# Four graph network layers over a dense 8192-node adjacency matrix

A Trainium2 kernel in raw Bass, and a series of changes to it. Each change is traced through the code, then its result is given.

The kernel makes six passes over 1024 by 1024 blocks of the adjacency matrix, eight row blocks to a pass. Row 0 and row 7 are unrolled with Python integers, and rows 1 to 6 run in a `Fori` with the row in a register. The sync engine loads tiles, the scalar and vector engines split or square them, the pool engine stages columns of `h`, and the tensor engine accumulates into `one_acc` and `two_acc`. The work that finishes a row (`take`, `middle`, `end`, `linear`, the transposes) is interleaved with the first body of the next row, except that the tensor engine issues its share for row 7 at the end of the pass. Counting semaphores carry all order between engines, for instance `used`, `split`, `acc_taken_act`, `acc_taken_dve`, `tall_half` and `h_ready`.

## The inputs

The reference program's inputs, by name, type and shape:

~~~text
x: float32 [8192, 64]
adj: float32 [8192, 8192]
L0_gnn_u: float32 [8192, 64]
L1_gnn_W: float32 [64, 128]
L2_gnn_t: float32 [1]
L3_gnn_W0: float32 [64, 64]
L3_gnn_b0: float32 [64]
L3_gnn_W1: float32 [64, 64]
L3_gnn_b1: float32 [64]
L3_gnn_W2: float32 [64, 64]
L3_gnn_b2: float32 [64]
~~~

## The kernel

This version passes the check below.

~~~python
from contextlib import ExitStack
import concourse.bass as bass
from concourse import mybir
P = 128
N = 8192
D = 64
TILES = N // P
BT = 8
BLOCK = BT * P
BLOCKS = N // BLOCK
ST = 4
CHUNK = 512
PASSES = 6
LINEAR = {2: 0, 4: 1, 5: 2, 6: 3}
NORM = {1: 0, 2: 1, 3: 2}
DIRECT = (3, 7)
SPLIT = [k for k in range(BT) if k not in DIRECT]
KEEP_FROM = 0.1
KEEP_SCALE = 1.0 / 0.9
EPS = 1e-5
TURN_H_AT, PE_AT = 0, 2
TAKE_AT, MIDDLE_AT, END_AT = 3, 4, 5
ALU = mybir.AluOpType
ACT = mybir.ActivationFunctionType
AX = mybir.AxisListType.X
F32 = mybir.dt.float32
F32R = mybir.dt.float32r
def bodies_before(s, r):
    if s == 1:
        return BLOCKS * r
    return BLOCKS * BLOCKS + (s - 2) * (BLOCKS * (BLOCKS + 1) // 2) + r * (r + 1) // 2
def squares_before(s, r):
    if s == 3:
        return r * (r - 1) // 2
    return BLOCKS * (BLOCKS - 1) // 2 + (s - 4) * (BLOCKS * (BLOCKS + 1) // 2) + r * (r + 1) // 2
def square_splits_before(s, r):
    return (s - 4) * (BLOCKS * (BLOCKS + 1) // 2) + r * (r + 1) // 2
def static(r):
    return isinstance(r, int)
def in_register(eng, value, top=1 << 14):
    if static(value):
        return value
    return eng.snap(eng.to_reg(value), donate=True, min_val=0, max_val=top)
def place(eng, s, r):
    return r if s % 2 else in_register(eng, BLOCKS - 1 - r, BLOCKS - 1)
def row_blocks(eng, row):
    row(0, 0)
    with eng.Fori(0, BLOCKS // 2 - 1) as i:
        row(eng.snap(2 * i + 1), 1)
        row(eng.snap(2 * i + 2), 0)
    row(BLOCKS - 1, 1)
class Body:
    def __init__(self, s, g, b, c, rb, jb, j, paired, corner):
        self.s, self.rb, self.jb, self.j, self.paired, self.corner = s, rb, jb, j, paired, corner
        self.loaded = g
        self.squared = b
        self.split = c
def bodies(eng, s, r, run):
    g = bodies_before(s, r)
    b = squares_before(s, r) if s >= 3 else 0
    c = square_splits_before(s, r) if s >= 4 else 0
    g, b, c = [v if static(v) else eng.snap(v) for v in (g, b, c)]
    rb = place(eng, s, r)
    run(Body(s, g, b, c, rb, rb, r, False, True))
    if s == 1 and not (static(r) and r == BLOCKS - 1):
        with eng.Fori(r + 1, BLOCKS) as j:
            run(Body(s, (BLOCKS - 1) * r + j, 0, 0, rb, j, j, False, False))
    if not (static(r) and r == 0):
        with eng.Fori(0, r) as j:
            jb = place(eng, s, j)
            run(Body(s, (BLOCKS - 1) * r + BLOCKS + j if s == 1 else g + 1 + j,
                     b + j if s == 3 else b + 1 + j, c + 1 + j, rb, jb, j, s < PASSES, False))
def half(s):
    return slice(0, D) if s % 2 else slice(D, 2 * D)
def build(nc, x_d, adj_d, u_d, w2_d, wl_d, eye_d, out_d):
    with ExitStack() as ctx:
        def sb(name, shape, dt=F32):
            return ctx.enter_context(nc.sbuf_tensor(name, shape, dt))
        def sem(name):
            return ctx.enter_context(nc.semaphore(name))
        adj = sb("adj", [P, BT, BLOCK])
        hi = sb("hi", [P, BT, BLOCK], F32R)
        lo = sb("lo", [P, BT, BLOCK], F32R)
        h = sb("h", [P, TILES, 2 * D])
        x = sb("x", [P, TILES, D])
        partial = sb("partial", [P, N])
        stat_two = sb("stat_two", [P, ST, 2, P], F32R)
        stat_one = sb("stat_one", [P, ST, 2, P], F32R)
        stat_raw = sb("stat_raw", [P, ST, P])
        tall = sb("tall", [P, BLOCK])
        lhs = sb("lhs", [P, BLOCK])
        w2 = sb("w2", [P, D])
        wl = sb("wl", [D + 1, 3, D])
        eye = sb("eye", [P, P])
        ones = sb("ones", [P, P], F32R)
        zeros = sb("zeros", [P, P], F32R)
        xc = sb("xc", [P, BT, D])
        xsq = sb("xsq", [P, BT, D])
        degree_sum = lhs[0:D, :]
        rsum, mneg, vsum, var, std, r0, nt, rstd = [
            sb(name, [P, BT]) for name in ("rsum", "mneg", "vsum", "var", "std", "r0", "nt", "rstd")]
        ps = ctx.enter_context(nc.psum_tensor("ps", [P, 8 * CHUNK], F32))
        acc = [ps[:, 0:BLOCK], ps[:, BLOCK:2 * BLOCK]]
        one_acc, two_acc = acc
        degree = ps[:, 2 * BLOCK:3 * BLOCK]
        lin = ps[:, 2 * BLOCK:2 * BLOCK + CHUNK]
        turned = ps[:, 3 * BLOCK:4 * BLOCK]
        adj_loaded = [sem(f"adj_loaded{k}") for k in range(BT)]
        x_loaded = sem("x_loaded")
        u_loaded = sem("u_loaded")
        weights_loaded = sem("weights_loaded")
        used = sem("used")
        copied = sem("copied")
        split = sem("split")
        squared = sem("squared")
        square_hi = sem("square_hi")
        square_split = sem("square_split")
        staged = sem("staged")
        stage_step = sem("stage_step")
        acc_taken_act = sem("acc_taken_act")
        acc_taken_dve = sem("acc_taken_dve")
        tall_half = sem("tall_half")
        tall_ready = sem("tall_ready")
        h_copied = sem("h_copied")
        h_turned = sem("h_turned")
        tall_turned = sem("tall_turned")
        lhs_ready = sem("lhs_ready")
        lin_done = sem("lin_done")
        h_ready = sem("h_ready")
        degree_ready = sem("degree_ready")
        var_ready = sem("var_ready")
        std_ready = sem("std_ready")
        step = sem("step")
        out_ready = sem("out_ready")
        stored = sem("stored")
        def row_done(s, r):
            return BT * bodies_before(s, r + 1) + BT
        def cols(rb):
            return bass.ds(rb * BLOCK, BLOCK)
        def before(s, r):
            if static(r) and r == 0:
                return (s - 1, BLOCKS - 1, 1)
            return (s, r - 1, None)
        block = ctx.enter_context(nc.Block())
        @block.sync
        def _(sp):
            def load(o):
                for k in range(BT):
                    tile = in_register(sp, o.rb * TILES + o.jb * BT + k, BLOCKS * TILES - 1)
                    free = BT * o.loaded + k + 1
                    if o.s <= 2:
                        sp.wait_ge(split, free)
                    elif o.s == 3 or o.s == 4 and static(o.j) and o.j == 0 and o.corner or k in DIRECT:
                        sp.wait_ge(used, free)
                    else:
                        sp.wait_ge(square_split, len(SPLIT) * o.split + SPLIT.index(k) + 1)
                    sp.dma_start(adj[:, k, :], adj_d[tile]).then_inc(adj_loaded[k], 16)
            for s in range(1, PASSES + 1):
                row_blocks(sp, lambda r, parity, s=s: bodies(sp, s, r, load))
        @block.gpsimd
        def _(pool):
            def stage(o):
                s, own = o.s, half(o.s)
                pool.sem_clear(stage_step)
                if s == 1 and not o.paired:
                    if static(o.rb) and o.rb == 0:
                        pool.wait_ge(h_ready, o.j + 1)
                elif o.corner and static(o.j) and o.j == 0:
                    pool.wait_ge(h_ready, BLOCKS * s)
                elif o.paired:
                    pool.wait_ge(h_ready, BLOCKS * s + o.j + 1)
                steps = 0
                for k in range(BT):
                    pool.wait_ge(used, BT * o.loaded + BT - ST + k + 1)
                    tile = h[:, bass.ds(o.jb * BT + k, 1), :].rearrange("p a c -> p (a c)")
                    if s >= 4 and k in DIRECT:
                        nc.gpsimd.tensor_copy(stat_raw[:, k % ST, :] if o.paired else stat_raw[:, k % ST, own],
                                              tile if o.paired else tile[:, own]).then_inc(staged, 1)
                        continue
                    if s == 3:
                        src, a, b = tile[:, own], stat_two[:, k % ST, 0, 0:D], stat_two[:, k % ST, 0, D:2 * D]
                    elif o.paired:
                        src, a, b = tile, stat_two[:, k % ST, 0, :], stat_two[:, k % ST, 1, :]
                    else:
                        src, a, b = tile[:, own], stat_one[:, k % ST, 0, own], stat_one[:, k % ST, 1, own]
                    nc.gpsimd.tensor_copy(a, src).then_inc(stage_step, 1)
                    steps += 1
                    if s == 3 and o.paired:
                        nc.gpsimd.tensor_copy(stat_raw[:, k % ST, :], tile).then_inc(stage_step, 1)
                        steps += 1
                    pool.wait_ge(stage_step, steps)
                    nc.gpsimd.tensor_tensor(b, src, a.bitcast(F32), ALU.subtract).then_inc(staged, 1)
            def fill(half_tiles, value):
                nc.gpsimd.memset(half_tiles.bitcast(F32), value).then_inc(stage_step, 1)
            for s in range(1, PASSES + 1):
                if s in (1, 2, 5, 6):
                    pool.sem_clear(stage_step)
                    other = half(s + 1)
                    if s > 1:
                        pool.wait_ge(used, row_done(s - 1, BLOCKS - 1))
                    fill(stat_one[:, :, 0, other], 1.0 if s == 1 else 0.0)
                    fill(stat_one[:, :, 1, other], 0.0)
                    pool.wait_ge(stage_step, 2)
                row_blocks(pool, lambda r, parity, s=s: bodies(pool, s, r, stage))
            for r in range(BLOCKS):
                rb = place(pool, PASSES, r)
                pool.wait_ge(out_ready, r + 1)
                pool.dma_start(out_d[:, rb * BT:rb * BT + BT, :], x[:, rb * BT:rb * BT + BT, :]).then_inc(stored, 16)
            pool.wait_ge(stored, 16 * BLOCKS)
        @block.tensor
        def _(pe):
            def products(out, st, k, moving, start=False):
                for m in moving:
                    for c in range(0, BLOCK, CHUNK):
                        last = nc.tensor.matmul(out[:, c:c + CHUNK], st, m[:, k, c:c + CHUNK], start=start, stop=False,
                                                skip_group_check=True)
                    start = False
                return last
            def clear(out, whole):
                for c in range(0, BLOCK, P if whole else CHUNK):
                    nc.tensor.matmul(out[:, c:c + P], zeros[:, :], zeros[:, :], start=c % CHUNK == 0, stop=False,
                                     skip_group_check=True)
            def multiply(o, parity, steps):
                s, own = o.s, half(o.s)
                for k in range(BT):
                    pe.wait_ge(staged, BT * o.loaded + k + 1)
                    start = o.corner and k == 0
                    if s <= 3:
                        pe.wait_ge(split, BT * o.loaded + BT + k + 1)
                    elif k in DIRECT:
                        pe.wait_ge(squared, BT * o.squared + k + 1)
                    else:
                        pe.wait_ge(square_split, len(SPLIT) * o.split + len(SPLIT) + SPLIT.index(k) + 1)
                    if s == 3:
                        last = products(one_acc, stat_two[:, k % ST, 0, :], k, (hi, lo), start)
                        if o.paired:
                            pe.wait_ge(squared, BT * o.squared + k + 1)
                            last = products(two_acc, stat_raw[:, k % ST, :], k, (adj,))
                    elif s >= 4 and k in DIRECT:
                        if o.paired:
                            last = products(acc[parity], stat_raw[:, k % ST, :], k, (adj,))
                        else:
                            last = products(acc[parity][own, :], stat_raw[:, k % ST, own], k, (adj,))
                    else:
                        out = acc[parity] if s > 1 else two_acc if o.paired else one_acc
                        st = stat_two if o.paired else stat_one
                        products(out, st[:, k % ST, 0, :], k, (hi, lo), start)
                        last = products(out, st[:, k % ST, 1, :], k, (hi,))
                        if s == 1 and o.paired:
                            last = products(degree, ones[:, :], k, (hi, lo))
                    last.then_inc(used, 1)
                    for do in steps.get(k, ()):
                        do()
            def turn_h(r):
                pe.wait_ge(h_copied, r + 1)
                pe.wait_ge(tall_half, BLOCKS + r)
                for t in range(BT):
                    last = nc.tensor.transpose(turned[:, t * P:(t + 1) * P], lhs[:, t * P:(t + 1) * P], eye[:, :])
                last.then_inc(h_turned, 1)
            def turn_sums(s, r):
                if s == 1:
                    pe.wait_ge(tall_ready, r + 1)
                else:
                    pe.wait_ge(acc_taken_dve, 2 * BLOCKS + r + 1)
                    pe.wait_ge(tall_half, 2 * BLOCKS + r + 1)
                for t in range(BT):
                    last = nc.tensor.transpose(turned[:, t * P:(t + 1) * P], tall[:, t * P:(t + 1) * P], eye[:, :])
                last.then_inc(tall_turned, 1)
            def linear(s, r):
                w = w2[:, :] if s == 2 else wl[:, LINEAR[s] - 1, :]
                src = tall[:, :] if s == 2 else lhs[0:D + 1, :]
                if s > 2:
                    pe.wait_ge(acc_taken_dve, BLOCKS * (s - 1) + r + 1)
                else:
                    pe.wait_ge(lhs_ready, r + 1)
                    pe.wait_ge(tall_half, BLOCKS + r + 1)
                for t in range(BT):
                    last = nc.tensor.matmul(lin[:, t * D:(t + 1) * D], src[:, t * P:(t + 1) * P], w, start=True, stop=True)
                last.then_inc(lin_done, 1)
            def steps_behind(s, r):
                if s in (1, 3):
                    return {PE_AT: [lambda: turn_sums(s, r)]}
                if s == 2:
                    return {TURN_H_AT: [lambda: turn_h(r)], PE_AT: [lambda: linear(s, r)]}
                return {PE_AT: [lambda: linear(s, r)]}
            pe.wait_ge(used, BT)
            pe.wait_ge(split, BT)
            pe.wait_ge(weights_loaded, 48)
            for s in range(1, PASSES + 1):
                def row(r, parity, s=s):
                    first = static(r) and r == 0
                    rows = BLOCKS * (s - 1) + r
                    if s > 1 or not first:
                        ago = 0 if s in (1, 3) or first else 1
                        pe.wait_ge(acc_taken_dve, rows - ago)
                        if s not in (2, 3, PASSES) or first and s != 3:
                            pe.wait_ge(acc_taken_act, rows - ago - (BLOCKS if s > 2 else 0))
                        elif s == 3 and not first:
                            pe.wait_ge(acc_taken_act, BLOCKS + r)
                    if s in (1, 3):
                        clear(two_acc, first)
                    if s == 1:
                        clear(degree, first)
                    behind = {} if first else steps_behind(*before(s, r)[:2])
                    bodies(pe, s, r, lambda o: multiply(o, parity, behind if o.corner else {}))
                row_blocks(pe, row)
                for do in [do for _, dos in sorted(steps_behind(s, BLOCKS - 1).items()) for do in dos]:
                    do()
        @block.scalar
        def _(act):
            act.dma_start(x[:, :, :], x_d).then_inc(x_loaded, 16)
            act.dma_start(partial[:, 0:TILES * D].rearrange("p (t d) -> p t d", d=D), u_d).then_inc(u_loaded, 16)
            act.dma_start(w2[:, :], w2_d).then_inc(weights_loaded, 16)
            act.dma_start(wl[:, :, :], wl_d).then_inc(weights_loaded, 16)
            act.dma_start(eye[:, :], eye_d).then_inc(weights_loaded, 16)
            def root(n):
                act.wait_ge(var_ready, n + 1)
                nc.scalar.activation(std[:, :], var[:, :], ACT.Sqrt).then_inc(std_ready, 1)
            def square(o, k):
                nc.scalar.activation(adj[:, k, :], adj[:, k, :], ACT.Square).then_inc(squared, 1)
            def square_behind(o, k):
                act.wait_ge(split, BT * o.loaded + BT + k + 1)
                square(o, k)
            def prepare(o, steps):
                s = o.s
                if s == 1 and static(o.rb) and o.rb == 0:
                    root(o.j)
                for k in range(BT):
                    act.wait_ge(adj_loaded[k], 16 * o.loaded + 16)
                    if s <= 3:
                        act.wait_ge(used, BT * o.loaded + k + 1)
                        nc.scalar.activation(hi[:, k, :], adj[:, k, :], ACT.Copy).then_inc(copied, 1)
                        if s == 3 and o.paired and k >= 1:
                            square_behind(o, k - 1)
                    else:
                        square(o, k)
                    for do in steps.get(k, ()):
                        do()
                if s == 3 and o.paired:
                    square_behind(o, BT - 1)
            def take(s, r, parity):
                rb = place(act, s, r)
                done = in_register(act, row_done(s, r))
                to = partial[half(s + 1), cols(rb)]
                n = (BLOCKS if s == 2 else 2 * BLOCKS) + r
                if s == 2:
                    act.wait_ge(h_turned, r + 1)
                    nc.scalar.activation(tall[D:2 * D, :], turned[D:2 * D, :], ACT.Copy).then_inc(tall_half, 1)
                    return
                act.wait_ge(used, done)
                if s == 1:
                    nc.scalar.activation(tall[:, :], one_acc, ACT.Copy).then_inc(tall_half, 1)
                    nc.scalar.activation(to, two_acc[half(2), :], ACT.Copy).then_inc(acc_taken_act, 1)
                elif s == 3:
                    nc.scalar.activation(tall[D:2 * D, :], one_acc[D:2 * D, :], ACT.Copy).then_inc(tall_half, 1)
                    nc.scalar.activation(to, two_acc[half(4), :], ACT.Copy).then_inc(acc_taken_act, 1)
                elif s < PASSES:
                    nc.scalar.activation(to, acc[parity][half(s + 1), :], ACT.Copy).then_inc(acc_taken_act, 1)
            def copy_h(r):
                rb = place(act, 2, r)
                act.wait_ge(h_ready, 2 * BLOCKS)
                act.wait_ge(degree_ready, BLOCKS)
                act.wait_ge(tall_half, BLOCKS + r)
                nc.scalar.activation(lhs[:, :].rearrange("p (t c) -> p t c", t=BT), h[:, bass.ds(rb * BT, BT), :],
                                     ACT.Copy).then_inc(h_copied, 1)
            def steps_behind(s, r, parity):
                steps = {TAKE_AT: [lambda: take(s, r, parity)]}
                if s == 2:
                    steps[TURN_H_AT] = [lambda: copy_h(r)]
                if s in NORM:
                    steps[END_AT] = [lambda: root(BLOCKS * (1 + NORM[s]) + r)]
                return steps
            for s in range(1, PASSES + 1):
                def row(r, parity, s=s):
                    behind = {}
                    if s > 1 or not (static(r) and r == 0):
                        behind = steps_behind(*before(s, r)[:2], 1 - parity)
                    bodies(act, s, r, lambda o: prepare(o, behind if o.corner else {}))
                row_blocks(act, row)
        @block.vector
        def _(dve):
            count = [0]
            def begin():
                dve.sem_clear(step)
                count[0] = 0
            def link(ins):
                count[0] += 1
                ins.then_inc(step, 1)
                dve.wait_ge(step, count[0])
            def wide(v):
                return v[:, :].unsqueeze(2).broadcast_to([P, BT, D])
            def norm_begin(xb):
                link(nc.vector.tensor_reduce(rsum[:, :], xb, AX, ALU.add))
                link(nc.vector.tensor_scalar(mneg[:, :], rsum[:, :], -1.0 / D, None, ALU.mult))
                link(nc.vector.tensor_tensor(xc[:, :, :], xb, wide(mneg), ALU.add))
                link(nc.vector.tensor_tensor(xsq[:, :, :], xc[:, :, :], xc[:, :, :], ALU.mult))
                link(nc.vector.tensor_reduce(vsum[:, :], xsq[:, :, :], AX, ALU.add))
                nc.vector.tensor_scalar(var[:, :], vsum[:, :], 1.0 / D, EPS, ALU.mult, ALU.add).then_inc(var_ready, 1)
            def norm_end(n, hb, keep=None):
                dve.wait_ge(std_ready, n + 1)
                link(nc.vector.reciprocal(r0[:, :], std[:, :]))
                link(nc.vector.tensor_tensor(nt[:, :], r0[:, :], r0[:, :], ALU.mult))
                link(nc.vector.tensor_tensor(nt[:, :], nt[:, :], var[:, :], ALU.mult))
                link(nc.vector.tensor_scalar(nt[:, :], nt[:, :], -0.5, 1.5, ALU.mult, ALU.add))
                link(nc.vector.tensor_tensor(rstd[:, :], r0[:, :], nt[:, :], ALU.mult))
                if keep is None:
                    nc.vector.scalar_tensor_tensor(hb, xc[:, :, :], 0.0, wide(rstd), ALU.max,
                                                   ALU.mult).then_inc(h_ready, 1)
                    return
                link(nc.vector.scalar_tensor_tensor(xsq[:, :, :], xc[:, :, :], 0.0, wide(rstd), ALU.max, ALU.mult))
                link(nc.vector.tensor_scalar(xc[:, :, :], keep, KEEP_FROM, KEEP_SCALE, ALU.is_ge, ALU.mult))
                nc.vector.tensor_tensor(hb, xsq[:, :, :], xc[:, :, :], ALU.mult).then_inc(h_ready, 1)
            nc.vector.memset(zeros[:, :].bitcast(F32), 0.0).then_inc(used, BT)
            nc.vector.memset(ones[:, :].bitcast(F32), 1.0).then_inc(split, BT)
            nc.vector.memset(rsum[:, :], 0.0).then_inc(square_split, len(SPLIT))
            dve.wait_ge(square_split, len(SPLIT))
            dve.wait_ge(x_loaded, 16)
            dve.wait_ge(u_loaded, 16)
            def prepare(o, steps):
                s = o.s
                if s == 1 and static(o.rb) and o.rb == 0:
                    begin()
                    norm_begin(x[:, bass.ds(o.j * BT, BT), :])
                    norm_end(o.j, h[:, bass.ds(o.j * BT, BT), half(1)],
                             keep=partial[:, bass.ds(o.j * BT * D, BT * D)].rearrange("p (t d) -> p t d", d=D))
                for k in range(BT):
                    if s <= 3:
                        dve.wait_ge(copied, BT * o.loaded + k + 1)
                        nc.vector.tensor_tensor(lo[:, k, :], adj[:, k, :], hi[:, k, :].bitcast(F32),
                                                ALU.subtract).then_inc(split, 1)
                    elif k in SPLIT:
                        n = len(SPLIT) * o.split + SPLIT.index(k) + 1
                        dve.wait_ge(squared, BT * o.squared + k + 1)
                        dve.wait_ge(used, BT * o.loaded + k + 1)
                        nc.vector.tensor_scalar(hi[:, k, :], adj[:, k, :], 1.0, None, ALU.mult).then_inc(square_hi, 1)
                        dve.wait_ge(square_hi, n)
                        nc.vector.tensor_tensor(lo[:, k, :], adj[:, k, :], hi[:, k, :].bitcast(F32),
                                                ALU.subtract).then_inc(square_split, 1)
                    for do in steps.get(k, ()):
                        do()
            def steps_behind(s, r, parity):
                def names():
                    rb = place(dve, s, r)
                    tiles = bass.ds(rb * BT, BT)
                    return rb, x[:, tiles, :], h[:, tiles, half(s)], h[:, tiles, half(s + 1)]
                def take():
                    rb = place(dve, s, r)
                    own = partial[half(s), cols(rb)]
                    begin()
                    dve.wait_ge(used, row_done(s, r))
                    if s == 1:
                        dve.wait_ge(tall_half, r + 1)
                        nc.vector.tensor_tensor(tall[0:D, :], tall[0:D, :], two_acc[0:D, :],
                                                ALU.add).then_inc(tall_ready, 1)
                        nc.vector.tensor_tensor(degree_sum, tall[D:2 * D, :], degree[D:2 * D, :],
                                                ALU.add).then_inc(acc_taken_dve, 1)
                    elif s == 2:
                        dve.wait_ge(degree_ready, BLOCKS)
                        link(nc.vector.tensor_tensor(tall[0:D, :], acc[parity][half(2), :], own, ALU.add))
                        nc.vector.tensor_tensor(tall[0:D, :], tall[0:D, :], partial[0:D, cols(rb)],
                                                ALU.mult).then_inc(lhs_ready, 1)
                        dve.wait_ge(lhs_ready, r + 1)
                        nc.vector.tensor_scalar(partial[half(3), cols(rb)], acc[parity][half(3), :], 1.0, None,
                                                ALU.mult).then_inc(acc_taken_dve, 1)
                    elif s == 3:
                        if static(r):
                            dve.wait_ge(h_turned, BLOCKS)
                            link(nc.vector.memset(lhs[D:D + 1, :], 1.0))
                        nc.vector.tensor_tensor(tall[0:D, :], one_acc[0:D, :], own, ALU.add).then_inc(acc_taken_dve, 1)
                    else:
                        nc.vector.tensor_tensor(lhs[0:D, :], acc[parity][half(s), :], own,
                                                ALU.add).then_inc(acc_taken_dve, 1)
                def middle():
                    rb, xb, own, nxt = names()
                    sums = turned.rearrange("p (t c) -> p t c", t=BT)
                    lint = lin.rearrange("p (t c) -> p t c", t=BT)
                    if s == 1:
                        dve.wait_ge(tall_turned, r + 1)
                        link(nc.vector.tensor_tensor(xb, sums[:, :, 0:D], xb, ALU.add))
                        norm_begin(xb)
                    elif s == 2:
                        dve.wait_ge(lin_done, r + 1)
                        link(nc.vector.scalar_tensor_tensor(xb, lint, 0.0, xb, ALU.max, ALU.add))
                        norm_begin(xb)
                    elif s == 3:
                        dve.wait_ge(tall_turned, BLOCKS + r + 1)
                        link(nc.vector.tensor_reduce(xc[:, :, :], turned.rearrange("p (t a c) -> p t c a", t=BT, a=2),
                                                     AX, ALU.add))
                        link(nc.vector.tensor_tensor(xsq[:, :, :], xc[:, :, :], own, ALU.mult))
                        link(nc.vector.tensor_reduce(rsum[:, :], xsq[:, :, :], AX, ALU.add))
                        link(nc.vector.tensor_scalar(mneg[:, :], rsum[:, :], -0.01, 1.0, ALU.mult, ALU.add))
                        link(nc.vector.scalar_tensor_tensor(xb, own, -0.1, xb, ALU.mult, ALU.add))
                        link(nc.vector.tensor_tensor(xb, xb, wide(mneg), ALU.add))
                        norm_begin(xb)
                    elif s < PASSES:
                        dve.wait_ge(lin_done, LINEAR[s] * BLOCKS + r + 1)
                        nc.vector.tensor_scalar(nxt, lint, 1.0, None, ALU.mult).then_inc(h_ready, 1)
                    else:
                        dve.wait_ge(lin_done, LINEAR[s] * BLOCKS + r + 1)
                        nc.vector.tensor_tensor(xb, lint, xb, ALU.add).then_inc(out_ready, 1)
                def end():
                    rb, xb, own, nxt = names()
                    norm_end(BLOCKS * (1 + NORM[s]) + r, nxt)
                    if s == 1:
                        dve.wait_ge(acc_taken_dve, r + 1)
                        link(nc.vector.tensor_scalar(degree_sum, degree_sum, 1.0, None, ALU.max))
                        nc.vector.reciprocal(partial[0:D, cols(rb)], degree_sum).then_inc(degree_ready, 1)
                steps = {TAKE_AT: [take], MIDDLE_AT: [middle]}
                if s in NORM:
                    steps[END_AT] = [end]
                return steps
            for s in range(1, PASSES + 1):
                def row(r, parity, s=s):
                    behind = {}
                    if s > 1 or not (static(r) and r == 0):
                        behind = steps_behind(*before(s, r)[:2], 1 - parity)
                    bodies(dve, s, r, lambda o: prepare(o, behind if o.corner else {}))
                row_blocks(dve, row)
            for _, dos in sorted(steps_behind(PASSES, BLOCKS - 1, 1).items()):
                for do in dos:
                    do()
def kernel(x, adj, L0_gnn_u, L1_gnn_W, L2_gnn_t, L3_gnn_W0, L3_gnn_b0, L3_gnn_W1, L3_gnn_b1, L3_gnn_W2, L3_gnn_b2):
    import numpy as np
    import concourse.bacc as bacc
    from concourse.bass_utils import run_bass_kernel_spmd
    def rows_on_partitions(a):
        return np.ascontiguousarray(np.asarray(a).reshape(TILES, P, D).transpose(1, 0, 2))
    weights = [(L3_gnn_W0, L3_gnn_b0), (L3_gnn_W1, L3_gnn_b1), (L3_gnn_W2, L3_gnn_b2)]
    arrays = {
        "x_in": rows_on_partitions(x),
        "adj_in": np.ascontiguousarray(np.asarray(adj).reshape(BLOCKS, BLOCK, TILES, P).transpose(0, 2, 3, 1)).reshape(
            BLOCKS * TILES, P, BLOCK),
        "u_in": rows_on_partitions(L0_gnn_u),
        "w2_in": np.ascontiguousarray(np.roll(np.asarray(L1_gnn_W).T, D, axis=0)),
        "wl_in": np.ascontiguousarray(np.stack([np.concatenate([np.asarray(w).T, np.asarray(b)[None, :]], axis=0)
                                                for w, b in weights], axis=1)),
        "eye_in": np.eye(P, dtype=np.float32),
    }
    nc = bacc.Bacc("TRN2", target_bir_lowering=False, num_devices=1)
    aps = [nc.dram_tensor(name, a.shape, mybir.dt.from_np(a.dtype), kind="ExternalInput").ap()
           for name, a in arrays.items()]
    out = nc.dram_tensor("out", (P, TILES, D), F32, kind="ExternalOutput").ap()
    build(nc, *aps, out)
    r = run_bass_kernel_spmd(nc, [arrays], core_ids=[0])
    return np.ascontiguousarray(r.results[0]["out"].transpose(1, 0, 2)).reshape(N, D)
~~~

## The check

Each version is built for the chip and then run in the instruction-level simulator with its race detector on. The run must end, and the outputs must be finite and agree with the reference within bounds. A version can fail by a data race (a PSUM bank conflict among them), a semaphore race, a deadlock, NaN or inf, wrong values, a read of memory that it has not written, or a refusal by the build. The simulator fills memory that was never written with NaN and refuses most reads of bytes that still belong to an earlier tile.

## Change 1, to the kernel above

~~~diff
--- before.py
+++ after.py
@@ -253,7 +253,8 @@
                         do()
             def turn_h(r):
                 pe.wait_ge(h_copied, r + 1)
-                pe.wait_ge(tall_half, BLOCKS + r)
+                if not (static(r) and r == 0):
+                    pe.wait_ge(tall_half, BLOCKS + r)
                 for t in range(BT):
                     last = nc.tensor.transpose(turned[:, t * P:(t + 1) * P], lhs[:, t * P:(t + 1) * P], eye[:, :])
                 last.then_inc(h_turned, 1)
@@ -345,13 +346,23 @@
                 n = (BLOCKS if s == 2 else 2 * BLOCKS) + r
                 if s == 2:
                     act.wait_ge(h_turned, r + 1)
+                    if not (static(r) and r == 0):
+                        act.wait_ge(lin_done, r)
+                    else:
+                        act.wait_ge(tall_turned, BLOCKS)
                     nc.scalar.activation(tall[D:2 * D, :], turned[D:2 * D, :], ACT.Copy).then_inc(tall_half, 1)
                     return
                 act.wait_ge(used, done)
                 if s == 1:
+                    if not (static(r) and r == 0):
+                        act.wait_ge(tall_turned, r)
                     nc.scalar.activation(tall[:, :], one_acc, ACT.Copy).then_inc(tall_half, 1)
                     nc.scalar.activation(to, two_acc[half(2), :], ACT.Copy).then_inc(acc_taken_act, 1)
                 elif s == 3:
+                    if static(r) and r == 0:
+                        act.wait_ge(lin_done, BLOCKS)
+                    else:
+                        act.wait_ge(tall_turned, BLOCKS + r)
                     nc.scalar.activation(tall[D:2 * D, :], one_acc[D:2 * D, :], ACT.Copy).then_inc(tall_half, 1)
                     nc.scalar.activation(to, two_acc[half(4), :], ACT.Copy).then_inc(acc_taken_act, 1)
                 elif s < PASSES:
@@ -359,8 +370,10 @@
             def copy_h(r):
                 rb = place(act, 2, r)
                 act.wait_ge(h_ready, 2 * BLOCKS)
-                act.wait_ge(degree_ready, BLOCKS)
-                act.wait_ge(tall_half, BLOCKS + r)
+                if static(r) and r == 0:
+                    act.wait_ge(degree_ready, BLOCKS)
+                else:
+                    act.wait_ge(h_turned, r)
                 nc.scalar.activation(lhs[:, :].rearrange("p (t c) -> p t c", t=BT), h[:, bass.ds(rb * BT, BT), :],
                                      ACT.Copy).then_inc(h_copied, 1)
             def steps_behind(s, r, parity):
@@ -455,7 +468,9 @@
                         nc.vector.tensor_tensor(degree_sum, tall[D:2 * D, :], degree[D:2 * D, :],
                                                 ALU.add).then_inc(acc_taken_dve, 1)
                     elif s == 2:
-                        dve.wait_ge(degree_ready, BLOCKS)
+                        if static(r) and r == 0:
+                            dve.wait_ge(tall_turned, BLOCKS)
+                            dve.wait_ge(degree_ready, BLOCKS)
                         link(nc.vector.tensor_tensor(tall[0:D, :], acc[parity][half(2), :], own, ALU.add))
                         nc.vector.tensor_tensor(tall[0:D, :], tall[0:D, :], partial[0:D, cols(rb)],
                                                 ALU.mult).then_inc(lhs_ready, 1)
@@ -463,11 +478,13 @@
                         nc.vector.tensor_scalar(partial[half(3), cols(rb)], acc[parity][half(3), :], 1.0, None,
                                                 ALU.mult).then_inc(acc_taken_dve, 1)
                     elif s == 3:
-                        if static(r):
+                        if static(r) and r == 0:
+                            dve.wait_ge(lin_done, BLOCKS)
+                        nc.vector.tensor_tensor(tall[0:D, :], one_acc[0:D, :], own, ALU.add).then_inc(acc_taken_dve, 1)
+                    else:
+                        if s == 4 and static(r) and r == 0:
                             dve.wait_ge(h_turned, BLOCKS)
                             link(nc.vector.memset(lhs[D:D + 1, :], 1.0))
-                        nc.vector.tensor_tensor(tall[0:D, :], one_acc[0:D, :], own, ALU.add).then_inc(acc_taken_dve, 1)
-                    else:
                         nc.vector.tensor_tensor(lhs[0:D, :], acc[parity][half(s), :], own,
                                                 ALU.add).then_inc(acc_taken_dve, 1)
                 def middle():
~~~

Waits guarding `tall`, `turned` and `lhs` are replaced or put under `static(r) and r == 0`, and the `memset` of `lhs[D:D+1, :]` moves to pass 4. Two things are to be checked: whether `copy_h` overwrites `lhs` only after `reciprocal` has read `degree_sum`, and whether the `memset` is emitted for some `r` that `take` receives, ahead of the first `linear` reading that row.

`copy_h` is called for rows 0 to 5 as registers and for the integers 6 and 7, so the arm with `act.wait_ge(degree_ready, BLOCKS)` is never built. For row 0 the other arm waits for `h_turned` at 0, which always holds. What remains is `h_ready` at 16. Its sixteenth increment comes from `norm_end` inside `end` of pass 1, row 7. Only afterwards does `end` issue the `ALU.max` on `degree_sum` and the `reciprocal` that reads it, and `degree_sum` is `lhs[0:D, :]`.

No other wait helps. `copy_h` of row 0 stands after tile 0 of body 65, whose waits on `adj_loaded[0]` and `used` reach back only to tile 0 of body 64. `end` runs after tile 5 of body 64. The scalar engine can overwrite `lhs` while `reciprocal` is still reading it.

The `memset` has the same kind of guard: `take` never receives the integer 0, so partition 64 of `lhs` never becomes ones. That would spoil the bias from pass 4 on, but the unordered write already occurs in pass 2.

Verdict: it fails with a data race.

Result: the version failed with a data race.

~~~text
RaceCondition: Single-core race (core 0)
WRITE(lhs) without proper synchronization with prior op READ(lhs) which is DVE instruction #769, but this WRITE is only synchronized with DVE instructions through #767.
Prior Instruction I-16023 : DVE Reciprocal wait:S[step]>=12 out=[dt.float32@partial_set+7168:[[8192, 64], [1, 1024]]] in=[dt.float32@lhs_set:[[1024, 64], [1, 1024]]]  update:S[degree_ready]++1
Current Instruction I-13848 : ACT Activation out=[dt.float32@lhs_set:[[1024, 128], [1, 1024]]] in=[dt.float32@h_set:R[Activation_tmp_13846][[8192, 128], [1, 1024]], 0, 1, 0] func=ActivationFunctionType.Copy  update:S[h_copied]++1
~~~

## Change 2, to the kernel above

~~~diff
--- before.py
+++ after.py
@@ -293,10 +293,8 @@
                     if s > 1 or not first:
                         ago = 0 if s in (1, 3) or first else 1
                         pe.wait_ge(acc_taken_dve, rows - ago)
-                        if s not in (2, 3, PASSES) or first and s != 3:
-                            pe.wait_ge(acc_taken_act, rows - ago - (BLOCKS if s > 2 else 0))
-                        elif s == 3 and not first:
-                            pe.wait_ge(acc_taken_act, BLOCKS + r)
+                        if s < PASSES or first:
+                            pe.wait_ge(acc_taken_act, rows - ago)
                     if s in (1, 3):
                         clear(two_acc, first)
                     if s == 1:
@@ -345,10 +343,18 @@
                 n = (BLOCKS if s == 2 else 2 * BLOCKS) + r
                 if s == 2:
                     act.wait_ge(h_turned, r + 1)
+                    if not (static(r) and r == 0):
+                        act.wait_ge(lin_done, r)
+                    else:
+                        act.wait_ge(tall_turned, BLOCKS)
                     nc.scalar.activation(tall[D:2 * D, :], turned[D:2 * D, :], ACT.Copy).then_inc(tall_half, 1)
+                    act.wait_ge(tall_half, BLOCKS + r + 1)
+                    act.sem_inc(acc_taken_act, 1)
                     return
                 act.wait_ge(used, done)
                 if s == 1:
+                    if not (static(r) and r == 0):
+                        act.wait_ge(tall_turned, r)
                     nc.scalar.activation(tall[:, :], one_acc, ACT.Copy).then_inc(tall_half, 1)
                     nc.scalar.activation(to, two_acc[half(2), :], ACT.Copy).then_inc(acc_taken_act, 1)
                 elif s == 3:
~~~

Pass 2 of `take` on the scalar engine now increments `acc_taken_act`, the tensor engine's waits on it become `rows - ago`, and waits on `lin_done` and `tall_turned` are added. Two things are to be checked: whether each new threshold counts exactly the `take` calls that must precede the overwriting of `acc`, and whether every such `take` can finish without work the tensor engine issues after that wait.

`take` on the scalar engine now adds one to `acc_taken_act` per row in passes 1 to 5. In pass 2 `act.wait_ge(tall_half, BLOCKS + r + 1)` stands before `act.sem_inc(acc_taken_act, 1)`, so the count follows the finished copy. Row r of pass s brings the count to 8(s − 1) + r + 1, and `rows` is 8(s − 1) + r. With `ago` 0 the wait covers row r − 1, as passes 1 and 3 need, since every row there reuses `one_acc` and `two_acc`. With `ago` 1 it covers row r − 2, the previous user of `acc[parity]`. Row 0 covers the earlier pass; pass 6 has no scalar read of `acc`.

`take` for row r − 1 follows tile 3 of row r's first body, whose tiles need only the body before. Outside pass 2 it needs `row_done(s, r - 1)` and, in pass 1, `turn_sums` of row r − 2, issued in row r − 1. In pass 2, `take` of row r − 2 needs `turn_h` of that row and `linear` of row r − 3, both issued earlier. `turn_h` of row 7 precedes pass 3's first wait.

Verdict: it passes the check.

Result: the version passed the check.

## Change 3, to the kernel above

~~~diff
--- before.py
+++ after.py
@@ -161,7 +161,6 @@
         def _(pool):
             def stage(o):
                 s, own = o.s, half(o.s)
-                pool.sem_clear(stage_step)
                 if s == 1 and not o.paired:
                     if static(o.rb) and o.rb == 0:
                         pool.wait_ge(h_ready, o.j + 1)
@@ -169,6 +168,7 @@
                     pool.wait_ge(h_ready, BLOCKS * s)
                 elif o.paired:
                     pool.wait_ge(h_ready, BLOCKS * s + o.j + 1)
+                pool.sem_clear(stage_step)
                 steps = 0
                 for k in range(BT):
                     pool.wait_ge(used, BT * o.loaded + BT - ST + k + 1)
@@ -253,7 +253,8 @@
                         do()
             def turn_h(r):
                 pe.wait_ge(h_copied, r + 1)
-                pe.wait_ge(tall_half, BLOCKS + r)
+                if not (static(r) and r == 0):
+                    pe.wait_ge(tall_half, BLOCKS + r)
                 for t in range(BT):
                     last = nc.tensor.transpose(turned[:, t * P:(t + 1) * P], lhs[:, t * P:(t + 1) * P], eye[:, :])
                 last.then_inc(h_turned, 1)
~~~

The clear of `stage_step` in `stage` moves below the waits on `h_ready`, and the `tall_half` wait in `turn_h` becomes conditional on `r`. Two things are to be checked: whether every earlier increment of `stage_step` has landed and been waited for when the clear runs, and whether the last readers of `turned` have finished before the transposes of each row overwrite it.

`stage_step` is raised only by the pool engine's `tensor_copy` calls and by `fill`. In `stage`, each tile with such copies passes `pool.wait_ge(stage_step, steps)`, where `steps` counts all copies of the body so far: 16 by the end of a paired body in pass 3, 8 in other bodies of passes 1 to 3, 6 from pass 4, where tiles 3 and 7 raise only `staged`. The two fills end in `pool.wait_ge(stage_step, 2)`. Nothing is outstanding when the next clear runs, the waits on `h_ready` never touch `stage_step`, and the clear still precedes the body's first copy.

`turn_h` receives rows 0 to 5 as registers, then the integers 6 and 7, so the `tall_half` wait is emitted for every row. At `BLOCKS + r` with r of at least 1, it means the scalar copy out of `turned` for row r − 1 is complete. Before row 0 the last reader is `middle` of pass 1, row 7. `copy_h` waits for `h_ready` at 16, raised by the vector engine after that read, and `h_copied` carries this to the tensor engine.

Verdict: it passes the check.

Result: the version passed the check.

## Change 4, on top of change 2

~~~diff
--- before.py
+++ after.py
@@ -293,8 +293,10 @@
                     if s > 1 or not first:
                         ago = 0 if s in (1, 3) or first else 1
                         pe.wait_ge(acc_taken_dve, rows - ago)
-                        if s < PASSES or first:
-                            pe.wait_ge(acc_taken_act, rows - ago)
+                        if s not in (2, 3, PASSES) or first and s != 3:
+                            pe.wait_ge(acc_taken_act, rows - ago - (BLOCKS if s > 2 else 0))
+                        elif s == 3 and not first:
+                            pe.wait_ge(acc_taken_act, BLOCKS + r)
                     if s in (1, 3):
                         clear(two_acc, first)
                     if s == 1:
~~~

The tensor engine's waits on `acc_taken_act` return to their earlier thresholds, while pass 2 of `take` still increments that semaphore. Two things are to be checked: whether `BLOCKS + r` in pass 3 is reached only after the scalar engine has read the previous row from `one_acc` and `two_acc`, and whether thresholds less `BLOCKS` in later passes still imply that `acc[parity]` has been read.

For row 1 of pass 3 the tensor engine waits for `acc_taken_act` at `BLOCKS + r`, which is 9. Pass 1 leaves the count at 8, and the kept `act.sem_inc(acc_taken_act, 1)` lifts it to 16 over pass 2, so 9 is met by pass 2, row 0. The scalar read of `two_acc[half(4), :]`, partitions 64 to 127, for row 0 of pass 3 raises the count to 17.

The wait on `acc_taken_dve` at 17 follows the vector engine's `take`, which stands behind the subtraction of tile 3. That implies the scalar copy of tile 3, and the scalar engine issues its own `take` after that copy. So `clear(two_acc, first)` can write `two_acc` on all 128 partitions during the scalar read. The Trainium skill's page "PSUM — Partial Sum Buffer" calls two engines in one bank and quadrant at once a collision.

Later thresholds are eight short as well: row 0 of pass 4 waits for 16, a count reached before any `take` of pass 3. Those waits no longer show that `acc[parity]` was read, but row 1 of pass 3 is issued first.

Verdict: it fails with a data race.

Result: the version failed with a data race.

~~~text
PsumBankConflict: PSUM bank conflict (core 0): PE WRITE(ps) and the earlier Activation READ(ps) both use PSUM bank 2, partitions 64-95, and nothing orders them: the earlier instruction is Activation instruction #875 and engine PE is only synchronized with Activation instructions through #873. Two engines may not access one 2048-byte PSUM bank within the same 32-partition quadrant at the same time, reads included and whether or not their bytes overlap (here partitions 64-127 on Activation and 0-127 on PE): the bank is one single-ported RAM per partition and the hardware does not arbitrate. On trn2 the NEFF runs to completion and NRT reports TRAINIUM_NC_ERROR_TYPE_PSUM_COLLISION (NRT_EXEC_COMPLETED_WITH_ERR, code 1004), a colliding read can return corrupted data and a colliding Activation or DVE write is mostly dropped; measured for every pairing of a PE write, an Activation read or write and a DVE read or write in one block, clean across quadrants and across banks. Order the two with a semaphore wait, or put them on different banks. (neuron-cc's scheduler fences such pairs, in a pass concourse does not run; Tile serializes the accesses to each PSUM bank.)
[cut]
~~~

## Change 5, to the kernel above

~~~diff
--- before.py
+++ after.py
@@ -455,7 +455,8 @@
                         nc.vector.tensor_tensor(degree_sum, tall[D:2 * D, :], degree[D:2 * D, :],
                                                 ALU.add).then_inc(acc_taken_dve, 1)
                     elif s == 2:
-                        dve.wait_ge(degree_ready, BLOCKS)
+                        if static(r) and r == 0:
+                            dve.wait_ge(tall_turned, BLOCKS)
                         link(nc.vector.tensor_tensor(tall[0:D, :], acc[parity][half(2), :], own, ALU.add))
                         nc.vector.tensor_tensor(tall[0:D, :], tall[0:D, :], partial[0:D, cols(rb)],
                                                 ALU.mult).then_inc(lhs_ready, 1)
~~~

In pass 2 of the vector engine's `take`, the wait on `degree_ready` is replaced by a wait on `tall_turned` under `static(r) and r == 0`. Two things are to be checked: whether `turn_sums` has finished reading `tall` before `take` writes `tall[0:D, :]`, and whether the remaining waits order each `reciprocal` write to `partial[0:D, cols(rb)]` before the multiply that reads it.

`take` receives row 0 only as a register, so the guarded wait on `tall_turned` is never built and pass 2 loses its wait on `degree_ready` outright. The last transposes reading `tall` in pass 1 are `turn_sums` of row 7. `middle` for that row waits for `tall_turned` at `r + 1`, which is 8, and precedes `take` of pass 2, row 0 on the vector queue. For later rows, `middle` of row r − 1 waits for `lin_done` at r, so `linear` has finished with `tall`.

`take` of row 0 reads `partial[0:D, cols(rb)]` with `rb` equal to 7, the columns of the last `reciprocal`, issued after tile 5 of body 64; the columns that later rows read were written earlier on the same queue. The subtractions of tiles 6 and 7 follow it. The tensor engine's last tile of body 64 waits for `split` at 528, raised by tile 7, and only then brings `used` to 528, which is `row_done(2, 0)`. The Trainium skill's page "VectorE: DVE Perf Modes" says a semaphore or one intervening Vector operation removes a stale same-engine read; here both stand between.

Verdict: it passes the check.

Result: the version passed the check.
